# A change to a kernel

A Trainium2 kernel in Tile for eight cores. Each change is traced through the code before it is run; then its result is given, and at the end why.

## The inputs

From the reference program:

~~~python
kernel_name = 'mk_prb_d1_jaxref_r4_e2b38f'
~~~

The reference program's inputs, by name, type and shape, before any split over the cores:

~~~text
L0_attn_hidden_states: bfloat16 [2, 4096, 512]
L0_attn_Wq: bfloat16 [512, 512]
L0_attn_Wk: bfloat16 [512, 512]
L0_attn_Wv: bfloat16 [512, 512]
L0_attn_Wb: bfloat16 [512, 16]
L0_attn_o_norm_weight: bfloat16 [32]
L0_attn_Wo: bfloat16 [512, 512]
L0_ffn_gate_w: bfloat16 [512, 1536]
L0_ffn_up_w: bfloat16 [512, 1536]
L0_ffn_down_w: bfloat16 [1536, 512]
L0_ffn_gate_scale: bfloat16 [1536]
L0_ffn_up_scale: bfloat16 [1536]
L0_ffn_down_scale: bfloat16 [512]
~~~

## The kernel

This version passes the check below.

~~~python
from itertools import islice
from concourse import mybir
import concourse.bass as bass
from concourse.masks import make_identity
from concourse.kernels.custom_comms.mesh import tile_mesh_allgather_device
from concourse.kernels.custom_comms.operand import get_peer_info
from concourse.libnrt import PhysicalAddress, logical_to_physical_core_id
BF = mybir.dt.bfloat16
F32 = mybir.dt.float32
I32 = mybir.dt.int32
I16 = mybir.dt.int16
ALU = mybir.AluOpType
ACTF = mybir.ActivationFunctionType
AX = mybir.AxisListType
MESH = ("core_a", "core_b", "hbm")
GROUPS = [list(range(8))]
def input_shard_spec():
    return {
        "L0_attn_hidden_states": (None, MESH, None),
        "L0_ffn_gate_w": (MESH, None),
        "L0_ffn_up_w": (MESH, None),
        "L0_ffn_down_w": (None, MESH),
        "L0_ffn_down_scale": (MESH,),
    }
def bc(ap, axis, n):
    a = ap.unsqueeze(axis)
    shape = list(a.shape)
    shape[axis] = n
    return a.to_broadcast(shape)
class Meter:
    def __init__(self, engine, fixed, rate):
        self.engine, self.fixed, self.rate, self.busy = engine, fixed, rate, 0.0
    def cost(self, out):
        n = 1
        for d in out.shape[1:]:
            n *= d
        return self.fixed + n / self.rate
    def __getattr__(self, name):
        op = getattr(self.engine, name)
        def call(*args, **kw):
            out = kw["out"] if "out" in kw else args[0]
            self.busy += self.cost(out if kw.get("in_") is None else kw["in_"])
            return op(*args, **kw)
        return call
def rsqrt(vec, eng, pool, x, n, tag):
    kind = tag if tag == "ln" else ""
    y = pool.tile([128, n], F32, name=f"{tag}_y", tag=f"rs_y{kind}", bufs=1)
    t = pool.tile([128, n], F32, name=f"{tag}_t", tag=f"rs_t{kind}", bufs=1)
    h = pool.tile([128, n], F32, name=f"{tag}_h", tag=f"rs_h{kind}", bufs=1)
    vec.tensor_single_scalar(out=t[:].bitcast(I32), in_=x[:].bitcast(I32), scalar=1, op=ALU.logical_shift_right)
    vec.tensor_scalar(out=y[:].bitcast(I32), in0=t[:].bitcast(I32), scalar1=-1.0, scalar2=float(0x5F3759DF), op0=ALU.mult, op1=ALU.add)
    eng.tensor_scalar(out=h[:], in0=x[:], scalar1=-0.5, scalar2=None, op0=ALU.mult)
    for _ in range(2):
        eng.tensor_tensor(out=t[:], in0=y[:], in1=y[:], op=ALU.mult)
        eng.tensor_tensor(out=t[:], in0=t[:], in1=h[:], op=ALU.mult)
        eng.tensor_scalar(out=t[:], in0=t[:], scalar1=1.5, scalar2=None, op0=ALU.add)
        eng.tensor_tensor(out=y[:], in0=y[:], in1=t[:], op=ALU.mult)
    return y
def kernel(tc, ins, outs):
    nc = tc.nc
    out = outs[0]
    pid = nc.vector.partition_id()
    x_in = ins["L0_attn_hidden_states"]
    PE = nc.tensor
    E = mybir.EngineType
    Q = [slice(32 * q, 32 * q + 32) for q in range(4)]
    H = [slice(0, 64), slice(64, 128)]
    mine = [nc.dram_tensor(f"ffn_mine{i}", [98304], BF) for i in range(2)]
    wall = [nc.dram_tensor(f"ffn_all{i}", [8 * 98304], BF) for i in range(2)]
    land = [nc.dram_tensor(f"land{t}", [8, 128, 512], BF).rearrange("r p n -> p r n") for t in range(4)]
    const = tc.sbuf_pool(name="const", bufs=1)
    sm = tc.sbuf_pool(name="small", bufs=2)
    work = tc.sbuf_pool(name="work", bufs=3)
    big = tc.sbuf_pool(name="bigp", bufs=1)
    ppb = tc.psum_pool(name="ppb", bufs=2)
    pps = tc.psum_pool(name="pps", bufs=3)
    with const as const, sm as sm, work as work, big as big, ppb as ppb, pps as pps:
        def t4(name):
            return big.tile([128, 2048], BF, name=name, tag="t4", bufs=9)
        def nt(name):
            return big.tile([128, 4096], BF, name=name, tag="nt", bufs=4)
        def w1(name):
            return work.tile([128, 1024], BF, name=name, tag="w1", bufs=5)
        def psum2(name):
            return pps.tile([128, 2, 512], F32, name=name, tag="ps")
        vec, act = Meter(nc.vector, 0.06, 960), Meter(nc.scalar, 0.05, 1200)
        def evac(out, in_):
            top = max(vec.busy, act.busy)
            for m in (vec, act):
                m.busy = max(m.busy, top - 3.0)
            if vec.busy + vec.cost(out) < act.busy + act.cost(out):
                vec.tensor_copy(out, in_)
            else:
                act.copy(out, in_)
        xe = nt("xe")
        xs = [xe[:, t * 512:t * 512 + 512] for t in range(8)]
        Wkq = nt("wkq")
        Wv_ = t4("wv")
        W = {"k": Wkq[:, 0:2048], "q": Wkq[:, 2048:4096], "v": Wv_[:]}
        wb = const.tile([128, 4, 16], BF, name="wb")
        def load_w(nm):
            nc.sync.dma_start(out=W[nm].rearrange("p (k n) -> p k n", k=4),
                              in_=ins["L0_attn_W" + nm].rearrange("(k p) n -> p k n", p=128))
        for t in range(4):
            nc.sync.dma_start(out=xs[t], in_=x_in[0, t * 128:t * 128 + 128, :])
        load_w("k")
        nc.sync.dma_start(out=wb[:], in_=ins["L0_attn_Wb"].rearrange("(k p) n -> p k n", p=128))
        load_w("q")
        load_w("v")
        for t in range(4):
            nc.sync.dma_start(out=xs[4 + t], in_=x_in[1, t * 128:t * 128 + 128, :])
        fuse0 = const.tile([128, 12, 512], BF, name="fuse0")
        gsh, ush, dsh = (fuse0[:, 4 * i:4 * i + 4].rearrange("p a b -> p (a b)") for i in range(3))
        dsc = sm.tile([128, 64], BF, name="dsc", bufs=1)
        warm = const.tile([128, 512], BF, name="warm")
        vec.memset(warm[:], 0.0)
        act.activation(warm[:, 0:1], warm[:, 0:1], ACTF.Silu)
        wps = psum2("wps")[:, 0]
        for i in range(16):
            PE.matmul(wps, warm[:, 0:128], warm[:], start=True, stop=True)
        ident = const.tile([128, 128], BF, name="ident")
        make_identity(nc, ident[:])
        i32t = const.tile([128, 32], BF, name="i32t")
        i64t = const.tile([128, 64], BF, name="i64t")
        mlow = const.tile([128, 64], BF, name="mlow")
        mupp = const.tile([128, 64], BF, name="mupp")
        minc = const.tile([128, 64], BF, name="minc")
        for t, val, cmp, step, mult in ((mlow, -1.0, ALU.is_gt, -1, 1), (mupp, -1.0, ALU.is_gt, 1, -1), (minc, 1.0, ALU.is_ge, 1, -1)):
            nc.gpsimd.memset(t[:], val)
            for c in range(2):
                nc.gpsimd.affine_select(out=t[H[c], :], in_=t[H[c], :], compare_op=cmp, fill=0.0, base=0,
                                        pattern=[[step, 64]], channel_multiplier=mult)
        with nc.allow_non_contiguous_dma(reason="column shards"):
            nc.gpsimd.dma_start(out=gsh[:, 0:768], in_=ins["L0_ffn_gate_w"].rearrange("i (h n) -> (i h) n", h=2))
            nc.gpsimd.dma_start(out=ush[:, 0:768], in_=ins["L0_ffn_up_w"].rearrange("i (h n) -> (i h) n", h=2))
            nc.gpsimd.dma_start(out=dsh[:, 0:768].rearrange("p (k n) -> p k n", k=12),
                                in_=ins["L0_ffn_down_w"].rearrange("(k p) n -> p k n", p=128))
            nc.gpsimd.dma_start(out=dsc[:], in_=ins["L0_ffn_down_scale"][:].partition_broadcast(128))
        ind = const.tile([128, 4], BF, name="ind")
        ind32 = const.tile([128, 4], BF, name="ind32")
        vec.memset(ind[:], 0.0)
        vec.memset(ind32[:], 0.0)
        for q in range(4):
            vec.memset(ind[Q[q], q:q + 1], 1.0)
            vec.memset(ind32[Q[q], q:q + 1], 1.0 / 32)
        xnT = const.tile([128, 4, 8, 128], BF, name="xnT")
        def norm(b):
            mv = sm.tile([128, 4, 2], F32, name="mv")
            for t in range(4):
                st = sm.tile([128, 6], F32, name="st")
                vec.bn_stats(out=st[:], in_=xs[b * 4 + t])
                vec.bn_aggr(out=mv[:, t, :], in_=st[:])
            ve = sm.tile([128, 4], F32, name="ve")
            vec.tensor_scalar(out=ve[:], in0=mv[:, :, 1], scalar1=1e-5, scalar2=None, op0=ALU.add)
            rstd = rsqrt(vec, nc.gpsimd if b else vec, sm, ve, 4, "ln")
            for t in range(4):
                ps = ppb.tile([128, 4, 128], BF, name="pT", tag="pb")
                xn = w1("xn")
                vec.tensor_scalar(out=xn[:, 0:512], in0=xs[b * 4 + t], scalar1=mv[:, t, 0:1], scalar2=rstd[:, t:t + 1],
                                        op0=ALU.subtract, op1=ALU.mult)
                for k in range(4):
                    PE.transpose(ps[:, k], xn[:, k * 128:k * 128 + 128], ident[:])
                if b == 0:
                    for _ in range(3):
                        PE.matmul(wps, warm[:, 0:128], warm[:], start=True, stop=True)
                cp = act.copy if t % 2 else vec.tensor_copy
                cp(xnT[:, :, b * 4 + t, :], ps[:])
                yield
        wg = const.tile([128, 4, 1536], BF, name="wg")
        wu = const.tile([128, 4, 1536], BF, name="wu")
        wo = const.tile([128, 4, 512], BF, name="wo")
        onw = const.tile([128, 1], BF, name="onw")
        onwf = const.tile([128, 1], F32, name="onwf")
        wd = const.tile([128, 8, 12, 64], BF, name="wd")
        gsc = const.tile([128, 12], BF, name="gsc")
        usc = const.tile([128, 12], BF, name="usc")
        gscf = const.tile([128, 12], F32, name="gscf")
        uscf = const.tile([128, 12], F32, name="uscf")
        def weights():
            for sh in (gsh, ush, dsh):
                qm = t4("qm")
                src, e, m = sh[:, 0:768], sh[:, 1024:1792], qm[:].bitcast(F32)[:, 0:768]
                vec.tensor_single_scalar(out=e.bitcast(I16), in_=src.bitcast(I16), scalar=0x7F80, op=ALU.bitwise_and)
                vec.tensor_scalar(out=m, in0=e, scalar1=2.0 ** -6, scalar2=1.5 * 2.0 ** 20, op0=ALU.max, op1=ALU.mult)
                qs_ = t4("qsum")
                s = qs_[:].bitcast(F32)[:, 0:768]
                nc.gpsimd.tensor_tensor(out=s, in0=m, in1=src, op=ALU.add)
                nc.gpsimd.tensor_tensor(out=src, in0=s, in1=m, op=ALU.subtract)
            dv = dsh[:, 0:768].rearrange("p (k n) -> p k n", k=12)
            nc.gpsimd.tensor_tensor(out=dv, in0=dv, in1=bc(dsc[:], 1, 12), op=ALU.mult)
            for sh, d in ((gsh, mine[0]), (ush, mine[1])):
                nc.gpsimd.dma_start(out=d[:].rearrange("(p f) -> p f", p=128), in_=sh[:, 0:768])
            with tc.collective(replica_groups=GROUPS, shared_outs=[wall[0][:], wall[1][:], wd[:]], sems=3) as cc:
                for sem, full, dst, src, pat in ((cc.sems[0], wall[0][:], wall[0][:], mine[0][:], "R c -> S (R c)"),
                                                 (cc.sems[1], wall[1][:], wall[1][:], mine[1][:], "R c -> S (R c)"),
                                                 (cc.sems[2], wd[:], wd[:].rearrange("p r k n -> p r (k n)"), dsh[:, 0:768], "R p f -> S p R f")):
                    inc = cc.remote_dma_broadcast_einops(dst, src, remote_sem=sem, repeat=pat)
                    cc.wait_inc(sem, inc, acquire=[full])
            for w, d in ((wg, wall[0]), (wu, wall[1])):
                nc.sync.dma_start(out=w[:], in_=d[:].rearrange("(k p n) -> p k n", k=4, p=128))
        def scales():
            nc.sync.dma_start(out=wo[:], in_=ins["L0_attn_Wo"].rearrange("(k p) n -> p k n", p=128))
            for q in range(4):
                nc.sync.dma_start(out=onw[Q[q], :], in_=ins["L0_attn_o_norm_weight"][:].unsqueeze(1))
            with nc.allow_non_contiguous_dma(reason="per-channel scales"):
                nc.sync.dma_start(out=gsc[:], in_=ins["L0_ffn_gate_scale"].rearrange("(m p) -> p m", p=128))
                nc.sync.dma_start(out=usc[:], in_=ins["L0_ffn_up_scale"].rearrange("(m p) -> p m", p=128))
            vec.tensor_copy(gscf[:], gsc[:])
            vec.tensor_copy(uscf[:], usc[:])
            vec.tensor_copy(onwf[:], onw[:])
            vec.tensor_scalar(out=wo[:], in0=wo[:], scalar1=onwf[:], scalar2=None, op0=ALU.mult)
        FU = [[fuse0[:, m] for m in range(12)], []]
        def ffn_gate_up(m, b):
            pg = ppb.tile([128, 512], F32, name="pg", tag="pb")
            for k in range(4):
                PE.matmul(pg[:], wg[:, k, m * 128:m * 128 + 128], xnT[:, k, b * 4:b * 4 + 4, :], start=k == 0, stop=k == 3)
            sg = work.tile([128, 512], BF, name="sg", bufs=2)
            act.activation(sg[:], pg[:], ACTF.Silu, scale=gscf[:, m:m + 1])
            yield
            pu = ppb.tile([128, 512], F32, name="pu", tag="pb")
            for k in range(4):
                PE.matmul(pu[:], wu[:, k, m * 128:m * 128 + 128], xnT[:, k, b * 4:b * 4 + 4, :], start=k == 0, stop=k == 3)
            vec.scalar_tensor_tensor(out=FU[b][m], in0=pu[:], scalar=uscf[:, m:m + 1], in1=sg[:],
                                           op0=ALU.mult, op1=ALU.mult)
            yield
        send = const.tile([128, 2, 4, 64], BF, name="send")
        ST = [{}, {}]
        qe = const.tile([128, 128], F32, name="qeps")
        def proj(b):
            S = ST[b]
            KQ = big.tile([128, 4, 4, 2, 128], BF, name="KQ", tag="kq", bufs=2)
            K4 = big.tile([128, 4, 16, 32], BF, name="K4", tag="k4", bufs=2)
            X = [big.tile([128, 2, 16, 96], BF, name="X", tag="x6", bufs=4) for _ in range(2)]
            S.update(KQ=KQ, K4=K4, X=X)
            ZE = big.tile([128, 9, 4, 64], BF, name="ZE", tag="ZE", bufs=2)
            S["ZE"] = ZE
            nc.gpsimd.memset(ZE[:, 1:9, :, 0:32], 0.0)
            nc.gpsimd.memset(ZE[:, 0, :, 32:64], 0.0)
            nc.gpsimd.tensor_copy(ZE[:, 0, :, 0:32], bc(i32t[:], 1, 4))
            pz = ppb.tile([128, 4, 16], F32, name="pz", tag="pb")
            for t in range(4):
                for k in range(4):
                    PE.matmul(pz[:, t, :], xnT[:, k, b * 4 + t, :], wb[:, k, :], start=k == 0, stop=k == 3)
            th = sm.tile([128, 64], F32, name="th")
            act.activation(th[:], pz[:].rearrange("p t h -> p (t h)"), ACTF.Tanh, scale=0.5)
            sx = sm.tile([128, 128], F32, name="sx")
            vec.tensor_scalar(out=sx[:, 64:128], in0=th[:], scalar1=0.5, scalar2=0.5, op0=ALU.mult, op1=ALU.add)
            kraw = []
            for t in range(4):
                if b == 0:
                    if t % 2 == 0:
                        pk2 = psum2("pk")
                    pk = pk2[:, t % 2]
                else:
                    pk = ppb.tile([128, 512], F32, name="pk", tag="pb")[:]
                for k in range(4):
                    PE.matmul(pk, xnT[:, k, b * 4 + t, :], W["k"][:, k * 512:k * 512 + 512], start=k == 0, stop=k == 3)
                ks = w1("ks")
                act.activation(ks[:, 0:512], pk, ACTF.Square)
                if b:
                    if t % 2 == 0:
                        kr = w1("kr")
                    act.copy(kr[:, t % 2 * 512:t % 2 * 512 + 512], pk)
                    pk = kr[:, t % 2 * 512:t % 2 * 512 + 512]
                vec.tensor_reduce(out=sx[:, t * 16:t * 16 + 16], in_=ks[:, 0:512].rearrange("p (h d) -> p h d", d=32), axis=AX.X, op=ALU.add)
                kraw.append(pk)
                yield
            vec.tensor_scalar(out=sx[:, 0:64], in0=sx[:, 0:64], scalar1=1e-24, scalar2=None, op0=ALU.max)
            rs = rsqrt(vec, nc.gpsimd if b else vec, sm, sx, 128, "kb")
            sqb = sm.tile([128, 64], F32, name="sqb")
            ksc = sm.tile([128, 64], F32, name="ksc")
            vec.tensor_tensor(out=sqb[:], in0=sx[:, 64:128], in1=rs[:, 64:128], op=ALU.mult)
            vec.tensor_tensor(out=ksc[:], in0=sqb[:], in1=rs[:, 0:64], op=ALU.mult)
            def scale_k(t):
                vec.tensor_tensor(out=K4[:, t], in0=kraw[t].rearrange("p (h d) -> p h d", d=32),
                                  in1=bc(ksc[:, t * 16:t * 16 + 16], 2, 32), op=ALU.mult)
                if t % 2:
                    nc.gpsimd.tensor_copy(X[t // 2][:, :, :, 0:32], K4[:, t - 1:t + 1])
            if b == 0:
                for t in range(4):
                    scale_k(t)
            for g in range(4):
                pq = ppb.tile([128, 512], F32, name="pq", tag="pb")
                for k in range(4):
                    PE.matmul(pq[:], W["q"][:, k * 512 + g * 128:k * 512 + g * 128 + 128], xnT[:, k, b * 4:b * 4 + 4, :], start=k == 0, stop=k == 3)
                (evac if b else act.copy)(KQ[:, :, g, :, 64:128], pq[:].rearrange("p (t c i) -> p t c i", t=4, c=2))
                if b:
                    scale_k(g)
                yield
            V = t4("V")
            Vv = V[:].rearrange("p (t h i) -> p t h i", t=4, h=16)
            S["V"] = Vv
            for t in range(4):
                pv = ppb.tile([128, 512], F32, name="pv", tag="pb")
                for k in range(4):
                    PE.matmul(pv[:], xnT[:, k, b * 4 + t, :], W["v"][:, k * 512:k * 512 + 512], start=k == 0, stop=k == 3)
                vr = w1("vr")
                act.activation(vr[:, 0:512], pv[:], ACTF.Silu)
                vec.tensor_tensor(out=Vv[:, t], in0=vr[:, 0:512].rearrange("p (h d) -> p h d", d=32),
                                        in1=bc(sqb[:, t * 16:t * 16 + 16], 2, 32), op=ALU.mult)
                yield
            for t in range(4):
                ps = ppb.tile([128, 4, 128], BF, name="pT", tag="pb")
                for g in range(4):
                    PE.transpose(ps[:, g, :], K4[:, t, g * 4:g * 4 + 4].rearrange("p h d -> p (h d)"), ident[:])
                evac(KQ[:, t, :, :, 0:64], ps[:].rearrange("p g (c i) -> p g c i", c=2))
            yield
            qs = t4("qs")
            qsv = qs[:].rearrange("p (a c i) -> p a c i", a=16, c=2)
            KQa = KQ[:].rearrange("p t g c x -> p (t g) c x")
            nc.gpsimd.tensor_tensor(out=qsv, in0=KQa[:, :, :, 64:128], in1=KQa[:, :, :, 64:128], op=ALU.mult)
            yield
            pqs = ppb.tile([128, 16, 4], F32, name="pqs", tag="pb")
            for tg in range(16):
                PE.matmul(pqs[:, tg, :], qs[:, tg * 128:tg * 128 + 128], ind[:], start=True, stop=True)
            vec.tensor_scalar(out=qe[:, b * 64:b * 64 + 64], in0=pqs[:].rearrange("p a q -> p (a q)"), scalar1=1e-24, scalar2=32.0 * 1e-5, op0=ALU.max, op1=ALU.mult)
        def op64(lhsT, rhs, out, flip, acc=None):
            for sh in range(2):
                p = psum2("p64")
                if acc is not None:
                    for r in range(2):
                        for c in range(2):
                            PE.matmul(p[H[r], c].rearrange("p (s i) -> p s i", i=64), i64t[H[c], :], acc[H[c], r, sh * 8:sh * 8 + 8], start=True, stop=False)
                for s_ in range(8):
                    for r in range(2):
                        for c in range(2):
                            o = p[H[r], c] if flip else p[H[c], r]
                            PE.matmul(o[:, s_ * 64:s_ * 64 + 64], lhsT[H[c], r, sh * 8 + s_], rhs[H[c], r, sh * 8 + s_],
                                      start=acc is None, stop=acc is None or s_ == 7)
                evac(out[:, :, sh * 8:sh * 8 + 8], p[:].rearrange("p r (s i) -> p r s i", i=64))
                yield 0.65
        def op128(lhsT, rhs, out):
            for sq in range(4):
                p = psum2("p128")
                pv = p[:].rearrange("p c (s w i) -> p c s w i", s=4, w=2)
                for r in range(2):
                    for c in range(2):
                        PE.matmul(pv[H[r], c, :, 1], i64t[H[c], :], rhs[H[c], r, sq * 4:sq * 4 + 4, 1], start=True, stop=False, skip_group_check=True)
                for s_ in range(4):
                    for r in range(2):
                        for c in range(2):
                            PE.matmul(pv[H[r], c, s_], lhsT[H[c], r, sq * 4 + s_], rhs[H[c], r, sq * 4 + s_], start=False, stop=s_ == 3, skip_group_check=True)
                evac(out[:, :, sq * 4:sq * 4 + 4].rearrange("p r s w i -> p r (s w i)"), p[:])
                yield 0.15
        def stream(b, th):
            S = ST[b]
            KQ, K4, X, Vv, ZE = S["KQ"], S["K4"], S["X"][th], S["V"], S["ZE"]
            def m4(name):
                return t4(name)[:].rearrange("p (u s i) -> p u s i", u=2, s=16)
            def n8(name):
                return nt(name)[:].rearrange("p (u s w i) -> p u s w i", u=2, s=16, w=2)
            Ar, N0, M0 = m4("Ar"), m4("N0"), m4("M0")
            for u in range(2):
                for t in range(2):
                    p = psum2("pal")
                    pv = p[:].rearrange("p j (g w i) -> p j g w i", g=4, w=2)
                    for g in range(4):
                        for c in range(2):
                            for j in range(2):
                                q = Q[2 * u + j]
                                PE.matmul(pv[H[c], j, g], KQ[q, 2 * th + t, g, c, 0:64], KQ[q, 2 * th + t, g, c, :], start=True, stop=True)
                    av = Ar[:, u].rearrange("p (j t g) i -> p j t g i", j=2, t=2)
                    act.copy(av[:, :, t], pv[:, :, :, 0])
                    xv = X[:, t].rearrange("p (g u j) x -> p u j g x", u=2, j=2)
                    xl_ = xv[:, u, :, :, 32:96]
                    mi = minc[:].unsqueeze(1).unsqueeze(1).to_broadcast([128, 2, 4, 64])
                    if t:
                        vec.tensor_tensor(out=xl_, in0=pv[:, :, :, 1], in1=mi, op=ALU.mult)
                    else:
                        act.copy(xl_, pv[:, :, :, 1])
                        nc.gpsimd.tensor_tensor(out=xl_, in0=xl_, in1=mi, op=ALU.mult)
                    if t == 0:
                        yield 0.6
                vec.tensor_tensor(out=N0[:, u], in0=Ar[:, u], in1=bc(mlow[:], 1, 16), op=ALU.mult)
                vec.tensor_tensor(out=M0[:, u], in0=Ar[:, u], in1=bc(mupp[:], 1, 16), op=ALU.mult)
                yield 0.6
            NT1 = n8("NT1"); M2 = m4("M2")
            yield from op64(N0, M0, M2, True)
            for sq in range(4):
                p = psum2("p128")
                pv = p[:].rearrange("p c (s w i) -> p c s w i", s=4, w=2)
                for r in range(2):
                    for c in range(2):
                        PE.matmul(pv[H[r], c, :, 1], i64t[H[c], :], N0[H[c], r, sq * 4:sq * 4 + 4], start=True, stop=False, skip_group_check=True)
                        PE.matmul(pv[H[r], c, :, 1], i64t[H[c], :], bc(i64t[H[c], :], 1, 4), start=False, stop=False, skip_group_check=True)
                for s_ in range(4):
                    for r in range(2):
                        for c in range(2):
                            PE.matmul(pv[H[r], c, s_, 0], M0[H[c], r, sq * 4 + s_], N0[H[c], r, sq * 4 + s_], start=False, stop=s_ == 3, skip_group_check=True)
                evac(NT1[:, :, sq * 4:sq * 4 + 4].rearrange("p r s w i -> p r (s w i)"), p[:])
                yield 0.15
            NT2 = n8("NT2"); M4 = m4("M4")
            yield from op64(NT1[:, :, :, 0], M2, M4, True)
            yield from op128(M2, NT1, NT2)
            NT3 = n8("NT3"); M8 = m4("M8")
            yield from op64(NT2[:, :, :, 0], M4, M8, True)
            yield from op128(M4, NT2, NT3)
            M16 = m4("M16"); T = m4("T")
            yield from op64(NT3[:, :, :, 0], M8, M16, True)
            yield from op64(M8, NT3[:, :, :, 1], T, True, acc=NT3[:, :, :, 1])
            for sh in range(2):
                p = psum2("pt4")
                for s_ in range(8):
                    for r in range(2):
                        for c in range(2):
                            PE.matmul(p[H[c], r, s_ * 64:s_ * 64 + 64], M16[H[c], r, sh * 8 + s_], T[H[c], r, sh * 8 + s_], start=True, stop=True)
                tv = T[:, :, sh * 8:sh * 8 + 8]
                vec.tensor_tensor(out=tv, in0=p[:].rearrange("p r (s i) -> p r s i", i=64), in1=tv, op=ALU.add)
                yield 0.75
            W32 = t4("W32")[:, 0:1024].rearrange("p (u s i) -> p u s i", u=2, s=16)
            for src, last in ((T, False), (W32, True)):
                p = psum2("p32")
                for s_ in range(16):
                    for r in range(2):
                        for c in range(2):
                            PE.matmul(p[H[c], r, s_ * 32:s_ * 32 + 32], M16[H[c], r, s_], src[H[c], r, s_, 0:32], start=True, stop=True)
                pv = p[:].rearrange("p r (s i) -> p r s i", i=32)
                if last:
                    vec.tensor_tensor(out=T[:, :, :, 0:32], in0=pv, in1=T[:, :, :, 0:32], op=ALU.add)
                else:
                    evac(W32, pv)
                yield 1.4
            for t in range(2):
                for hh in range(2):
                    p = psum2("pzg")
                    for k in range(4):
                        for j in range(2):
                            h = hh * 8 + j * 4 + k
                            g, hq = h // 4, h % 4
                            for c in range(2):
                                PE.matmul(p[H[c], j, k * 96:k * 96 + 96], T[H[c], hq // 2, (hq % 2) * 8 + t * 4 + g], X[H[c], t, h], start=True, stop=True)
                    evac(X[:, t, hh * 8:hh * 8 + 8].rearrange("p (j k) x -> p j (k x)", j=2), p[:, :, 0:384])
                    yield 0.65
            p = psum2("pe")
            for t in range(2):
                for g in range(4):
                    for hq in range(4):
                        h = g * 4 + hq
                        for c in range(2):
                            PE.matmul(p[Q[hq], c, (t * 4 + g) * 32:(t * 4 + g) * 32 + 32], X[H[c], t, h, 0:32], Vv[H[c], 2 * th + t, h], start=True, stop=True)
            for c in range(2):
                n0 = 1 + 4 * th + c
                evac(ZE[:, n0:n0 + 3:2, :, 32:64], p[:, c, 0:256].rearrange("p (t g i) -> p t g i", t=2, g=4))
            yield 1.7
            for t in range(2):
                p = psum2("pf")
                pv = p[:, :, 0:384].rearrange("p c (g x) -> p c g x", g=4)
                for g in range(4):
                    for hq in range(4):
                        h = g * 4 + hq
                        for c in range(2):
                            PE.matmul(pv[Q[hq], c, g], K4[H[c], 2 * th + t, h], X[H[c], t, h], start=True, stop=True)
                kv = KQ[:, 2 * th + t].rearrange("p g c x -> p c g x")
                vec.tensor_tensor(out=kv[:, :, :, 0:32], in0=i32t[:].unsqueeze(1).unsqueeze(1).to_broadcast([128, 2, 4, 32]), in1=pv[:, :, :, 0:32], op=ALU.subtract)
                vec.tensor_tensor(out=kv[:, :, :, 64:128], in0=kv[:, :, :, 64:128], in1=pv[:, :, :, 32:96], op=ALU.subtract)
                yield 0.75
            if th == 0:
                S["HO"] = t4("HO")[:].rearrange("p (t g c i) -> p t g c i", t=4, g=4, c=2)
            HO = S["HO"]
            p = psum2("po2")
            for t in range(2):
                for g in range(4):
                    for hq in range(4):
                        h = g * 4 + hq
                        for c in range(2):
                            PE.matmul(p[Q[hq], c, (t * 4 + g) * 64:(t * 4 + g) * 64 + 64], Vv[H[c], 2 * th + t, h], X[H[c], t, h, 32:96], start=True, stop=True)
            evac(HO[:, 2 * th:2 * th + 2].rearrange("p t g c i -> p c (t g) i"), p[:].rearrange("p c (a i) -> p c a i", i=64))
            yield 1.7
        def late(b, th):
            S = ST[b]
            KQ, ZE, HO = S["KQ"], S["ZE"], S["HO"]
            for n in range(4 * th, 4 * th + 4):
                t, c = n // 2, n % 2
                p = psum2("psn")
                pv = p[:, 0, 0:256].rearrange("p (g x) -> p g x", g=4)
                for g in range(4):
                    for hq in range(4):
                        PE.matmul(pv[Q[hq], g], KQ[Q[hq], t, g, c, 0:32], ZE[Q[hq], n, g, :], start=True, stop=True)
                vec.tensor_tensor(out=ZE[:, n + 1], in0=pv, in1=ZE[:, n + 1], op=ALU.add)
                yield
            if th == 0:
                return
            pt = sm.tile([128, 128], BF, name="pt")
            ptt = sm.tile([128, 128], BF, name="ptt")
            vec.tensor_copy(pt[:].rearrange("p (g i) -> p g i", g=4), ZE[:, 8, :, 0:32])
            vec.transpose(out=ptt[:], in_=pt[:])
            vec.tensor_copy(send[:, b, :, 0:32], ptt[:].rearrange("p (g i) -> p g i", g=4))
            vec.tensor_copy(send[:, b, :, 32:64], ZE[:, 8, :, 32:64])
            yield
        def late2(b, t2):
            S = ST[b]
            KQ, ZE, HO = S["KQ"], S["ZE"], S["HO"]
            if t2 == 0:
                S["QE"] = t4("QE")[:].rearrange("p (t g c i) -> p t g c i", t=4, g=4, c=2)
            QE = S["QE"]
            for half in (0, 32):
                p = psum2("pqe")
                pv = p[:].rearrange("p t (c g i) -> p t c g i", c=2, g=4)
                for t in range(2):
                    for c in range(2):
                        for g in range(4):
                            for hq in range(4):
                                PE.matmul(pv[Q[hq], t, c, g], ZE[Q[hq], (2 * t2 + t) * 2 + c, g, half:half + 32], KQ[Q[hq], 2 * t2 + t, g, c, 64:128], start=True, stop=True)
                for t in range(2):
                    if half == 0:
                        evac(QE[:, 2 * t2 + t].rearrange("p g c i -> p c g i"), pv[:, t])
                    else:
                        ho = HO[:, 2 * t2 + t].rearrange("p g c i -> p c g i")
                        vec.tensor_tensor(out=ho, in0=pv[:, t], in1=ho, op=ALU.add)
                yield 1.2
        def seq(*gens):
            for g_ in gens:
                yield from g_
        def ffn(b, wait=0):
            for _ in range(wait):
                yield
            for m in range(12):
                if b and m % 6 == 0:
                    fz = big.tile([128, 6, 512], BF, name="fuse1", tag="x6", bufs=4)
                    FU[1] += [fz[:, i] for i in range(6)]
                yield from ffn_gate_up(m, b)
        XL, YX, SSEL = [], [], []
        def xload(b):
            xl = t4("xl")[:].rearrange("p (t n) -> p t n", t=4)
            nc.sync.dma_start(out=xl, in_=x_in[b].rearrange("(t p) n -> p t n", p=128))
            XL.append(xl)
        def exchange(b):
            allz = big.tile([128, 8, 4, 64], BF, name="allz", tag="k4", bufs=2)
            ST[b]["az"] = allz
            tile_mesh_allgather_device(tc, allz[:].rearrange("p r g s -> p r (g s)"), send[:, b].rearrange("p g s -> p (g s)"),
                                       "R p f -> S p R f", replica_groups=GROUPS)
            yield
        def prefix(b):
            az = ST[b]["az"]
            sall_ = w1("sall")
            sall = sall_[:].rearrange("p (r g i) -> p r g i", r=8, g=4)
            nc.gpsimd.memset(sall[:, 0], 0.0)
            vec.tensor_copy(sall[:, 1], az[:, 0, :, 32:64])
            for j in range(1, 7):
                p = psum2("pj")
                pj = p[:, 0, 0:128].rearrange("p (g i) -> p g i", g=4)
                for g in range(4):
                    for hq in range(4):
                        PE.matmul(pj[Q[hq], g, :], az[Q[hq], j, g, 0:32], sall[Q[hq], j, g, :], start=True, stop=True)
                vec.tensor_tensor(out=sall[:, j + 1], in0=pj, in1=az[:, j, :, 32:64], op=ALU.add)
                yield
            ssel = const.tile([128, 4, 32], BF, name=f"ssel{b}")
            vec.tensor_copy(ssel[:].rearrange("p g i -> p (g i)"), sall_[:][:, bass.ds(pid * 128, 128)])
            SSEL.append(ssel)
            yield
        def attn_out(b):
            S = ST[b]
            OTv = t4("OT")[:].rearrange("p (t g n) -> p t g n", t=4, g=4)
            S["OT"] = OTv
            QEv = S["QE"].rearrange("p t g c i -> p t g (c i)")
            HOv = S["HO"].rearrange("p t g c i -> p t g (c i)")
            osq = t4("osq")[:].rearrange("p (t g n) -> p t g n", t=4, g=4)
            pgs = []
            for g2 in range(2):
                p = psum2("pot")
                pv = p[:].rearrange("p j (t n) -> p j t n", t=4)
                for j in range(2):
                    g = 2 * g2 + j
                    PE.matmul(pv[:, j], ident[:], HOv[:, :, g], start=True, stop=False, skip_group_check=True)
                    for hq in range(4):
                        PE.matmul(pv[Q[hq], j], SSEL[b][Q[hq], g, :], QEv[Q[hq], :, g], start=False, stop=True, skip_group_check=True)
                pg = pv.rearrange("p j t n -> p t j n")
                act.activation(osq[:, :, 2 * g2:2 * g2 + 2], pg, ACTF.Square)
                if b == 0:
                    evac(OTv[:, :, 2 * g2:2 * g2 + 2], pg)
                pgs.append(pg)
                yield
            pos = psum2("pos")
            for t in range(4):
                for g in range(4):
                    PE.matmul(pos[:, 0, (t * 4 + g) * 4:(t * 4 + g) * 4 + 4], osq[:, t, g], ind32[:], start=True, stop=True)
            if b:
                for g2 in range(2):
                    act.copy(OTv[:, :, 2 * g2:2 * g2 + 2], pgs[g2])
            r2 = sm.tile([128, 64], F32, name="r2")
            vec.tensor_tensor(out=r2[:], in0=pos[:, 0, 0:64], in1=qe[:, b * 64:b * 64 + 64], op=ALU.add)
            rr = rsqrt(vec, vec if b else nc.gpsimd, sm, r2, 64, "ro")
            rb = t4("rb")[:].rearrange("p (a i) -> p a i", i=32)
            for t2 in range(2):
                vec.tensor_copy(rb[:, t2 * 32:t2 * 32 + 32], bc(rr[:, t2 * 32:t2 * 32 + 32], 2, 32))
            yield
            for t2 in range(2):
                p = psum2("pbr")
                for j in range(2):
                    for g in range(4):
                        a0 = ((2 * t2 + j) * 4 + g) * 4
                        PE.matmul(p[:, j, g * 128:g * 128 + 128], rb[:, a0:a0 + 4, :].rearrange("p a i -> p (a i)"), ident[:], start=True, stop=True)
                ov = OTv[:, 2 * t2:2 * t2 + 2].rearrange("p t g n -> p (t g n)")
                vec.tensor_tensor(out=ov, in0=p[:].rearrange("p j n -> p (j n)"), in1=ov, op=ALU.mult)
                yield
        def down(b, t, py, last):
            for m in range(12):
                PE.matmul(py[:].rearrange("p (r n) -> p r n", r=8), FU[b][m][:, t * 128:t * 128 + 128], wd[:, :, m], start=m == 0, stop=last and m == 11)
                if m % 4 == 3:
                    yield
        def mix(b, t, py, first):
            for g in range(4):
                PE.matmul(py[:], ST[b]["OT"][:, t, g], wo[:, g, :], start=first and g == 0, stop=g == 3)
        def tiles0():
            for t in range(4):
                py = ppb.tile([128, 512], F32, name="py", tag="pb")
                yield from down(0, t, py, False)
                mix(0, t, py, False)
                vec.tensor_tensor(out=XL[0][:, t], in0=py[:], in1=XL[0][:, t], op=ALU.add)
                yield
        def down1(n):
            xload(1)
            yx = t4("yx")[:].bitcast(F32).rearrange("p (t n) -> p t n", t=2)
            YX.append(yx)
            for t in range(n):
                py = ppb.tile([128, 512], F32, name="py", tag="pb")
                yield from down(1, t, py, True)
                vec.tensor_tensor(out=yx[:, t], in0=py[:], in1=XL[1][:, t], op=ALU.add)
        def tile1(t, n):
            py = ppb.tile([128, 512], F32, name="pw", tag="pb")
            if t >= n:
                for _ in down(1, t, py, False):
                    pass
            mix(1, t, py, t < n)
            vec.tensor_tensor(out=XL[1][:, t], in0=py[:], in1=YX[0][:, t] if t < n else XL[1][:, t], op=ALU.add)
        fill, owed = [], [0.0]
        def pump(k):
            owed[0] += k
            while owed[0] >= 1:
                owed[0] -= 1
                while fill and next(fill[0], "end") == "end":
                    fill.pop(0)
        def step(f):
            f()
            yield
        def turns(g_, f):
            for _ in g_:
                yield
                next(f)
                yield
        def rest(chain, per):
            for _ in chain:
                pump(per)
        p0, p1 = proj(0), proj(1)
        with tc.manual_schedule(engines={E.PE, E.DVE, E.Activation}):
            for _ in norm(0):
                pass
            for q in range(4):
                vec.tensor_copy(i32t[Q[q], :], ident[Q[q], Q[q]])
            for c in range(2):
                vec.tensor_copy(i64t[H[c], :], ident[H[c], H[c]])
            weights()
            for _ in range(14):
                next(p0)
        with tc.manual_schedule(engines={E.PE}):
            f0 = ffn(0)
            fill += [norm(1), islice(p1, 9), step(scales), turns(islice(p1, 4), f0), p0, islice(f0, 2), p1, f0, ffn(1)]
            lanes = [[stream(0, 0), stream(1, 0)], [stream(0, 1), stream(1, 1)]]
            chain, due, n = [], 0.0, 0
            def follow():
                while chain:
                    w = next(chain[0], "end")
                    if w != "end":
                        return w or 0.2
                    chain.pop(0)
                return 0
            while lanes[1]:
                for i, lane in enumerate(lanes):
                    if not lane or i and n < 19:
                        continue
                    w = next(lane[0], None)
                    if w is None:
                        lane.pop(0)
                        b = 1 - len(lane)
                        chain += [late(b, i), late2(b, 0)] if i == 0 else [late(b, 1)]
                        if i and b == 0:
                            chain += [exchange(0), late2(0, 1), prefix(0), attn_out(0)]
                        continue
                    pump(w * (2.2 if n < 19 else 0.58 if lanes[0] else 0.9))
                    due += 0.6
                    if due >= 1:
                        due -= 1
                        pump(0.4 * follow())
                n += 1
            xload(0)
            late_fill = [tiles0()]
            while chain:
                if len(chain) == 1:
                    fill += late_fill
                    late_fill = []
                follow()
                pump(1)
            for _ in exchange(1):
                pass
            fill.append(down1(2))
            rest(late2(1, 1), 0.5)
            rest(prefix(1), 1)
            last = attn_out(1)
            for _ in range(2):
                next(last)
                pump(1)
            next(last)
            while fill:
                pump(1)
            for _ in last:
                pass
            for t in range(4):
                tile1(t, 2)
        for t in range(4):
            land.append(nt("land")[:].rearrange("p (r n) -> p r n", r=8))
        with tc.collective(replica_groups=GROUPS, shared_outs=land, sems=8) as cc:
            for arm in tc.SwitchCoreId([E.Pool, E.SP], n=128):
                r = arm.logical % 8
                core = [PhysicalAddress.from_phys(logical_to_physical_core_id(arm.logical - r + k), node_id=arm.node_id_4) for k in range(8)]
                if r:
                    info = get_peer_info(arm.pa, core[0])
                    for t in range(8):
                        cc.remote_dma(land[t][:, r], XL[t // 4][:, t % 4], remote_sem=cc.sems[t], pid=info.peer_pid, routing_id=info.peer_routing_id,
                                      dma_engine_mask=info.peer_dma_mask)
                else:
                    total = sum(get_peer_info(core[k], core[0]).peer_dma_mask.bit_count() for k in range(1, 8))
                    cc.wait_entry_barrier(synchronizes=land)
                    for t in range(8):
                        cc.wait_inc(cc.sems[t], total, acquire=[land[t]])
                    for t in range(8):
                        b, n0 = t // 4, (t % 4) * 128
                        nc.sync.dma_start(out=out[b, n0:n0 + 128, :], in_=XL[t // 4][:, t % 4])
                        ov = out[b].rearrange("(r q p) d -> q p r d", r=8, q=4)
                        nc.sync.dma_start(out=ov[t % 4, :, 1:8], in_=land[t][:, 1:8])
~~~

## The check

Each version is built for the chip and then run in the instruction-level simulator with its race detector on. The run must end, and the outputs must be finite and agree with the reference within bounds. A version can fail by a data race, a semaphore race, a deadlock, NaN or inf, wrong values, a read of memory that it has not written, or a refusal by the build. The simulator fills memory that was never written with NaN and refuses most reads of bytes that still belong to an earlier tile. Tile gives a tile its slot at its first write; tiles of one tag take their slots in the order in which the code first writes them, while other ready work may be reordered; a deadlock over slots is found when the kernel is built.

## Change 1, to the kernel above

~~~diff
--- before.py
+++ after.py
@@ -364,16 +364,14 @@
                     xv = X[:, t].rearrange("p (g u j) x -> p u j g x", u=2, j=2)
                     xl_ = xv[:, u, :, :, 32:96]
                     mi = minc[:].unsqueeze(1).unsqueeze(1).to_broadcast([128, 2, 4, 64])
-                    if t:
-                        vec.tensor_tensor(out=xl_, in0=pv[:, :, :, 1], in1=mi, op=ALU.mult)
-                    else:
+                    if t == 0:
                         act.copy(xl_, pv[:, :, :, 1])
                         nc.gpsimd.tensor_tensor(out=xl_, in0=xl_, in1=mi, op=ALU.mult)
-                    if t == 0:
-                        yield 0.6
+                        yield 0.4
                 vec.tensor_tensor(out=N0[:, u], in0=Ar[:, u], in1=bc(mlow[:], 1, 16), op=ALU.mult)
                 vec.tensor_tensor(out=M0[:, u], in0=Ar[:, u], in1=bc(mupp[:], 1, 16), op=ALU.mult)
-                yield 0.6
+                vec.tensor_tensor(out=xl_, in0=pv[:, :, :, 1], in1=mi, op=ALU.mult)
+                yield 0.4 if u == 0 else 1.4
             NT1 = n8("NT1"); M2 = m4("M2")
             yield from op64(N0, M0, M2, True)
             for sq in range(4):
@@ -409,17 +407,19 @@
                 yield 0.75
             W32 = t4("W32")[:, 0:1024].rearrange("p (u s i) -> p u s i", u=2, s=16)
             for src, last in ((T, False), (W32, True)):
-                p = psum2("p32")
-                for s_ in range(16):
-                    for r in range(2):
-                        for c in range(2):
-                            PE.matmul(p[H[c], r, s_ * 32:s_ * 32 + 32], M16[H[c], r, s_], src[H[c], r, s_, 0:32], start=True, stop=True)
-                pv = p[:].rearrange("p r (s i) -> p r s i", i=32)
-                if last:
-                    vec.tensor_tensor(out=T[:, :, :, 0:32], in0=pv, in1=T[:, :, :, 0:32], op=ALU.add)
-                else:
-                    evac(W32, pv)
-                yield 1.4
+                for sh in range(2):
+                    p = psum2("p32")
+                    ss = slice(sh * 8, sh * 8 + 8)
+                    for s_ in range(8):
+                        for r in range(2):
+                            for c in range(2):
+                                PE.matmul(p[H[c], r, s_ * 32:s_ * 32 + 32], M16[H[c], r, sh * 8 + s_], src[H[c], r, sh * 8 + s_, 0:32], start=True, stop=True)
+                    pv = p[:, :, 0:256].rearrange("p r (s i) -> p r s i", i=32)
+                    if last:
+                        vec.tensor_tensor(out=T[:, :, ss, 0:32], in0=pv, in1=T[:, :, ss, 0:32], op=ALU.add)
+                    else:
+                        evac(W32[:, :, ss], pv)
+                    yield 0.7
             for t in range(2):
                 for hh in range(2):
                     p = psum2("pzg")
~~~

### Trace

1. The hunks, in order.
 - Hunk 1 (`stream`, first loop): the `t == 1` product into `xl_` moves behind the writes of `N0` and `M0`. Yield weights go from 0.6, 0.6, 0.6, 0.6 to 0.4, 0.4, 0.4, 1.4. It touches the `ps` PSUM tile `pal`, `X`, and the `t4` tiles `N0` and `M0`.
 - Hunk 2 (`W32` loop): each of the two passes splits into two halves over `sh`, using 8 slots, 256 columns and `ss`. Four yields of 0.7 replace two of 1.4. It touches tag `ps`, tile `W32` (tag `t4`, bufs=9) and `T`.

2. Hunk 1, data. After the `t` loop, `pv`, `xl_` and `mi` are those of t = 1, and no `psum2` or yield comes between. The columns `pv[:, :, :, 1]` were written by that trip's matmuls, with c = 0, 1 and j = 0, 1 covering both partition halves and both banks. t = 0 keeps its copy and GpSimd product, and GpSimd reads only SBUF there. VectorE takes one PSUM input and writes SBUF, which is legal. Values are unchanged.

3. Hunk 2, data. For sh = 0 and 1, matmuls write `p[H[c], r, s_*32 : s_*32+32]` for s_ = 0..7, which is columns 0..255 of each bank. The read is `p[:, :, 0:256]`, exactly those. Each matmul starts with `start=True, stop=True`, so cleared bits do no harm. `W32[:, :, ss]` covers slots 0..7, then 8..15. In the last pass, half sh reads only `W32` half sh and updates only `T` half sh. No unwritten byte is read and shapes match.

4. Yield counts steer the interleave, so they need counting. One `stream` now yields: 4 (first loop) + 2 (M2) + 4 (NT1) + 2 (M4) + 4 + 2 (M8) + 4 + 2 (M16) + 2 (T) + 2 (pt4) + 4 (p32) + 4 (pzg) + 1 + 2 + 1 = 40; before it was 38. Lane 0 runs `stream(0, 0)` at n = 0..39, pops at n = 40, and starts `stream(1, 0)` at n = 41 (before: n = 39). Lane 1 still starts at n = 19.

5. Does `stream(1, 0)` find its operands? `pump` reaches about 17.3 units by n = 19 and about 30.7 by n = 41. `p1` finishes at unit 26 (4 norm, 9, 1, 8, 2, 1, then its tail). So `KQ`, `X`, `V` and `ZE` of batch 1 are written earlier in code: closed by `S.update(KQ=KQ, K4=K4, X=X)` and its followers.

6. Is the `t4` order still safe? PE is issued in code order under `tc.manual_schedule(engines={E.PE})`, so a slot wait on PE's path can block. The two lanes by n, in the new version:
 - Lane 0, `stream(1, 0)`: first loop 41–44, M2 45–46, NT1 47–50, M4 51–52.
 - Lane 1, `stream(0, 1)`: M8 35–36, op128 37–40, M16 41–42, T 43–44, pt4 45–46, p32 first pass (writes `W32`) 47–48, second pass (reads `W32`) 49–50.

 In the old version lane 0 had NT1 at 45–48, and lane 1 wrote `W32` at 47 and read it at 48, after lane 0's part of n = 48.

7. Where does `QE` of batch 0 come? `due` gains 0.6 per step. By the end of n = 39, 61 steps give 36.6. `late(0, 0)` enters the chain at n = 40, and the follow calls fall at n = 40, 41, 42, 43, 44. The first four exhaust its four yields, and the fifth enters `late2(0, 0)`, whose `evac(QE[...])` is the first write, around n = 44. A rounding shift of one call still leaves it before n = 47.

8. Live `t4` tiles when lane 1 first writes `W32` (n = 47):
 - `V` of batch 0: read later by `pe` and `po2` of `stream(0, 1)`.
 - `V` of batch 1: read later by `stream(1, 0)`.
 - `HO` of batch 0 (n = 39): read by `late2` and `attn_out`.
 - `QE` of batch 0: read by `attn_out`.
 - `M16` and `T` of lane 1: read by p32.
 - `M2` of lane 0: read by M4 and op128 from n = 51.
 - `N0` and `M0` of lane 0: read by NT1 to its last group at n = 50.

 That is nine. `Ar` of lane 0 is free after n = 44, `M8` of lane 1 after its T product, and `Wv_`, `qs` and the weights' temporaries earlier. With `tag="t4", bufs=9`, `W32` is the tenth.

9. Can one of the nine be released before `W32` is needed? PE order is: n = 47 NT1 sq 0, p32 sh 0; n = 48 NT1 sq 1, p32 sh 1; n = 49 NT1 sq 2, then the second pass `PE.matmul(p[H[c], r, ...], M16[...], src[...])` with `src` = `W32`; n = 50 NT1 sq 3. The matmul at n = 49 waits for `evac(W32[:, :, ss], pv)`, which waits for a slot. The earliest releases are `N0` and `M0`, whose last readers are `PE.matmul(... M0[H[c], r, sq * 4 + s_], N0[...])` at sq = 3, behind that blocked matmul on PE. The other seven have readers still later on PE. This is a cycle.

10. Does this count also condemn the passing kernel? There `W32` is likewise the tenth at n = 47, but NT1 sq 3 is lane 0's step of n = 48, ahead of lane 1's second p32 pass in the same n. `N0` and `M0` are released, `W32` gets its slot, and the chain moves. The count thus fits the version that passes.

11. PSUM: the two pending halves of p32 hold two of the three `ps` slots, which only tightens the same knot. Reordering on VectorE or ScalarE cannot help, since PE's order is fixed.

12. Weighing: values, bounds and operand rules hold. The slot cycle over `t4` follows from PE's code order and does not depend on timing, so the build should find it before anything runs. The forecast is a deadlock over slots, with `W32` of `stream(0, 1)` waiting on `N0`/`M0` of `stream(1, 0)`.

Verdict before the run: it deadlocks (chance of passing: 6 in 100).

### Result

The version deadlocked.

~~~text
concourse.bass_interp.DeadlockException: Deadlock detected!
Tile allz_4410 (needed by I-4412, InstRemoteDMABroadcastHostgenTriggerAnt from custom_comms/mesh.py::135) is waiting for a slot of tag 'k4' of pool 'bigp' (bufs=2); all of that tag's slots are held by K4_314, K4_630.
Tile W32_3256 (needed by I-3290, InstTensorCopy from kernel.py::43) is waiting for a slot of tag 't4' of pool 'bigp' (bufs=9); all of that tag's slots are held by HO_2497, M0_2635, M16_2662, M2_3013, N0_2634, QE_2899, T_2663, V_1011, V_421.
If the tiles on a line above must be live at the same time, raise bufs= for their tag or give some of them another tag.
Core 0, ins I-3384, InstMatmult from kernel.py::416 deadlocked waiting for instruction I-3290, InstTensorCopy from kernel.py::43 to complete in instruction I-3384
Core 0, ins I-3385, InstMatmult from kernel.py::416 deadlocked waiting for instruction I-3290, InstTensorCopy from kernel.py::43 to complete in instruction I-3385
Core 0, ins I-3385, InstMatmult from kernel.py::416 deadlocked waiting for instruction I-3384, InstMatmult from kernel.py::416 to start in instruction I-3385
Core 0, ins I-3386, InstMatmult from kernel.py::416 deadlocked waiting for instruction I-3385, InstMatmult from kernel.py::416 to start in instruction I-3386
Core 0, ins I-3387, InstMatmult from kernel.py::416 deadlocked waiting for instruction I-3384, InstMatmult f
~~~

## Trying a fix

Steps 8 and 9 found this fault. W32_3256 waits while HO, QE, T_2663, M16, M2, V, V, N0_2634 and M0_2635 hold all nine t4 slots. W32 fills only 1024 columns, so tag w1 fits it; a tenth t4 buffer would exceed SBUF.

~~~diff
--- before.py
+++ after.py
@@ -406,5 +406,5 @@
                 vec.tensor_tensor(out=tv, in0=p[:].rearrange("p r (s i) -> p r s i", i=64), in1=tv, op=ALU.add)
                 yield 0.75
-            W32 = t4("W32")[:, 0:1024].rearrange("p (u s i) -> p u s i", u=2, s=16)
+            W32 = w1("W32")[:].rearrange("p (u s i) -> p u s i", u=2, s=16)
             for src, last in ((T, False), (W32, True)):
                 for sh in range(2):
~~~

With W32 under w1, t4 peaks at nine near n = 45 to 50, and M4 follows at n = 51 after N0 and M0 are free. The w1 neighbours are short-lived: ks and vr wait on no later matmul, both kr tiles are gone by then, and sall is one tile. SBUF size stays the same. The remaining risk is a later t4 peak of nine around attn_out(0), near n = 72, or a second fault hidden so far; both look unlikely. Chance of passing: 87 in 100.

The patched version passed the check.

The run confirms that, with `W32` under tag `w1`, no slot cycle remains and the check passes; the patched version was not run on a chip. The patch cures the fault for the check. It keeps both hunks and every yield, adds no buffer, and gives up one of the five `w1` slots while a `W32` tile lives. That a tenth `t4` buffer would exceed SBUF was tested by no run.

## Why change 1 failed

Under `tc.manual_schedule(engines={E.PE})`, PE issues in code order, so a tile that waits for a slot needs a holder whose last use, on whatever engine, does not wait for the new tile's first PE reader or for a PE instruction behind it. Before the change, the 38 yields placed lane 0's last NT1 group ahead of lane 1's second `p32` pass. The two added yields in `stream` reversed that order.

On a chip. The build stops while the instructions are being ordered, so no program exists and nothing reaches a chip.

The trace in hindsight. Steps 6 to 9 decided it: they counted the live `t4` tiles and found the blocked PE order, and the message bears out that count. Step 4's recount holds: 4+2+4+2+4+2+4+2+2+2+4+4+1+2+1 = 40, against 38. Step 5's `pump` totals and step 7's `due` arithmetic served only to place tiles, and the message confirms that `QE` and both `V` were live. Step 10's account fits the first kernel's pass, though no run lists its slots. The line about `allz` and `k4` was not forecast; it is a consequence, and it went away in the patched version, which moved only `W32`.

To carry over. When a change adds or moves yields in interleaved generators whose PE order is fixed, recount each lane's steps and list the live tiles of a full tag at each first write, checking that some holder's last use, on whatever engine, needs no PE instruction at or behind the first PE reader of the new tile.
